# A change to a kernel

A Trainium2 kernel in raw Bass. Each change is traced through the code before it is run; then its result is given, and at the end why.

## The inputs

From the reference program:

~~~python
kernel_name = 'mk_flamingo_gated_d2_seqx_r8_715ac1'
~~~

The reference program's inputs, by name, type and shape:

~~~text
x: float32 [8, 128, 256]
ctx_2048: float32 [8, 128, 256]
g_xattn: float32 [2]
g_ffn: float32 [2]
L0_xattn_Wq: float32 [256, 256]
L0_xattn_bq: float32 [256]
L0_xattn_Wk: float32 [256, 256]
L0_xattn_bk: float32 [256]
L0_xattn_Wv: float32 [256, 256]
L0_xattn_bv: float32 [256]
L0_xattn_Wo: float32 [256, 256]
L0_xattn_bo: float32 [256]
L0_ffn_router_w: float32 [256, 8]
L0_ffn_gate_w: float32 [8, 256, 512]
L0_ffn_up_w: float32 [8, 256, 512]
L0_ffn_down_w: float32 [8, 512, 256]
L1_xattn_q_w: float32 [256, 256]
L1_xattn_q_b: float32 [256]
L1_xattn_k_w: float32 [256, 256]
L1_xattn_k_b: float32 [256]
L1_xattn_v_w: float32 [256, 256]
L1_xattn_v_b: float32 [256]
L1_xattn_k_img_w: float32 [256, 256]
L1_xattn_k_img_b: float32 [256]
L1_xattn_v_img_w: float32 [256, 256]
L1_xattn_v_img_b: float32 [256]
L1_xattn_o_w: float32 [256, 256]
L1_xattn_o_b: float32 [256]
L1_xattn_norm_q_w: float32 [256]
L1_xattn_norm_k_w: float32 [256]
L1_xattn_norm_k_img_w: float32 [256]
L1_ffn_ln1_w: float32 [256]
L1_ffn_ln2_w: float32 [256]
L1_ffn_wq: float32 [256, 2048]
L1_ffn_wk: float32 [256, 2048]
L1_ffn_wv: float32 [256, 2048]
L1_ffn_wo: float32 [2048, 256]
L1_ffn_gate_w: float32 [16, 256]
L1_ffn_eg_w: float32 [16, 176, 256]
L1_ffn_eu_w: float32 [16, 176, 256]
L1_ffn_ed_w: float32 [16, 256, 176]
L1_ffn_sg_w: float32 [352, 256]
L1_ffn_su_w: float32 [352, 256]
L1_ffn_sd_w: float32 [256, 352]
~~~

## The kernel

This version passes the check below. Parts that the changes do not touch are left out, as marked.

~~~python
from contextlib import ExitStack
import concourse.bass as bass
from concourse import mybir
F32 = mybir.dt.float32
F32R = mybir.dt.float32r
BF16 = mybir.dt.bfloat16
ALU = mybir.AluOpType
ACT = mybir.ActivationFunctionType
AX = mybir.AxisListType
B, S, D = 8, 128, 256
P = 128
T = B * S
C = D // P
XH, XD = 16, 16
AH, AD = 16, 128
E0, I0 = 8, 512
E1, I1, SI = 16, 176, 352
TOPK = 6
HALF = T // 2
NEG = -3.0e38
LN_EPS, RMS_EPS = 1e-5, 1e-6
HT = P // XD
CTX = 4
SLOTS = T // P + E0 - 1
EW = 2 * C * I0 + I0 // P * D
# ... lines 26 to 31 stand in the diff
    def __init__(self, eng, sem):
        self.eng, self.sem, self.base, self.n = eng, sem, 0, 0
    def link(self, ins):
        self.n += 1
        ins.then_inc(self.sem, 1)
        self.eng.wait_ge(self.sem, self.base + self.n)
# ... lines 38 to 40 left out
def after(eng, sem, n):
    if isinstance(n, int) and n <= 0:
        return
    eng.wait_ge(sem, n)
def build(nc, ctx_d, x_d, wx_d, vec_d, col_d, gate_d, rw0_d, rw1_d, moe0_d, moe1_d, attn_d, attnv_d, out_d):
    stack = ExitStack()
    with stack:
        def sb(name, shape, dt=F32, where=None):
            return (where or stack).enter_context(nc.sbuf_tensor(name, shape, dt))
        def sem(name):
            return stack.enter_context(nc.semaphore(name))
        PS = stack.enter_context(nc.psum_tensor("PS", [P, 8, 512], F32))
# ... lines 53 to 61 left out
        rank8 = sb("rank8", [P, E0])
        rw = sb("rw", [P, C, E0 + E1])
        tile_starts = sb("tile_starts", [P, B])
        upto = sb("upto", [P, E0, E0])
        earlier = sb("earlier", [P, P])
        ones = sb("ones", [P, P])
        tile_ids = sb("tile_ids", [P, SLOTS])
# ... lines 69 to 81 left out
        def vec(name):
            return vecs[:, VEC.index(name), :]
        def col(name, c):
            return cols[:, COL.index(name), c:c + 1]
        w0 = ExitStack()
        WE = sb("WE", [P, E0, EW], where=w0)
        FX = sb("FX", [P, B, D], where=w0)
        rT = sb("rT", [P, C, T], where=w0)
        class Xb:
            def __init__(m, n, where):
# ... lines 92 to 101 left out
                if n == 0:
                    m.cT = [buf(f"cT{i}", C, S) for i in range(CTX)]
                    m.v17 = buf("v17", 3, XH, XD + 1)
                else:
                    m.sq = buf("sq", C, S)
        a = ExitStack()
# ... lines 108 to 121 stand in the diff
        route = sb("route", [P, B, E0], where=e)
        rexp = sb("rexp", [P, B, E0], where=e)
        hot = sb("hot", [P, B + 2, E0], where=e)
        sums_to = [sb(f"sums_to{n}", [P, 4 + B, E0], where=e) for n in (2, 4, 8)]
        rmax = sb("rmax", [P, B], where=e)
        rfirst = sb("rfirst", [P, B], where=e)
        place = sb("place", [P, B + 1, E0], where=e)
        more_than = sb("more_than", [P, E0, E0], where=e)
        tiles_of = sb("tiles_of", [P, E0], where=e)
        ends = sb("ends", [P, E0], where=e)
        starts = sb("starts", [P, E0], where=e)
        below = sb("below", [P, SLOTS, E0], where=e)
        posf = sb("posf", [P, B], where=e)
        pos = sb("pos", [P, B], mybir.dt.uint32, e)
        exf = sb("exf", [P, SLOTS], where=e)
# ... lines 137 to 142 stand in the diff
        tT = sb("tT", [P, C, T], where=l1)
        tTh = sb("tTh", [P, C, T], F32R, l1)
        tTl = sb("tTl", [P, C, T], F32R, l1)
        Z = sb("Z", [P, B, D], where=l1)
# ... lines 147 to 190 left out
        xs_d = nc.dram_tensor("xs_d", (SLOTS * P, D), F32).ap()
        ys_d = nc.dram_tensor("ys_d", (SLOTS * P, D), F32).ap()
# ... lines 193 to 201 left out
        class Xs:
            def __init__(s, n):
# ... lines 204 to 214 left out
                s.ctx_in = [sem(f"x{n}_ctx_in{i}") for i in range(CTX)]
        class f1:
# ... lines 217 to 233 left out
            w_in = [sem(f"f1_w_in{i}") for i in range(2)]
# ... lines 235 to 237 left out
            g_done = sem("f1_g_done")
            u_done = sem("f1_u_done")
# ... lines 240 to 249 left out
        class Es:
            n_done, n_last, lg_done, ex_done, hot_done, place_done, pos_done = (
                sem("e_" + k) for k in ("n_done", "n_last", "lg_done", "ex_done", "hot_done", "place_done", "pos_done"))
            w_in, zero_in, scattered, ctx_in = (sem("e_" + k) for k in ("w_in", "zero_in", "scattered", "ctx_in"))
            gathered = [sem(f"e_gathered{b}") for b in range(B)]
            kv_done, kv_free, kms_done, krs_done = (sem("e_" + k) for k in ("kv_done", "kv_free", "kms_done", "krs_done"))
            k1_ready, kt_done, kt_free = (sem("e_" + k) for k in ("k1_ready", "kt_done", "kt_free"))
            xs_in = [sem("e_xs_in0"), sem("e_xs_in1")]
# ... lines 258 to 263 stand in the diff
        n_done, n_last, thi_done = (sem("n_" + k) for k in ("n_done", "n_last", "thi_done"))
        aw_in = [sem("aw_in0"), sem("aw_in1")]
        av_in, av_split = sem("av_in"), sem("av_split")
        aw_split, ring_done, ring_act, ring_dve, ahi_done = (
# ... lines 268 to 270 left out
        def pool_wait(pool, sm_, n):
            after(pool, sm_, n)
            if not isinstance(n, int):
                pool.sem_inc(pool_turns, 1)
        def barrier(eng, k):
            eng.drain().then_inc(phase_end, 1)
            eng.wait_ge(phase_end, 5 * k)
        def fill(n, bank):
            for _ in range(n):
                nc.tensor.matmul(PS[:, bank, :], zeros[:, 0:P], zeros[:, :], start=True, stop=True)
# ... lines 281 to 311 left out
        def head_product(pe, h, par, which, half, si, cs=range(C)):
            w, out = which * D, PS[:, si % 4, :]
            for c in cs:
# ... lines 315 to 326 left out
        def router_product(b):
            for c in range(C):
                m = nc.tensor.matmul(PS[:, 2, b * E0:(b + 1) * E0], rT[:, c, b * S:(b + 1) * S], rw[:, c, 0:E0], start=(c == 0), stop=(c == C - 1))
            return m
        def xattn_pe(pe, L):
            s, m_ = xs[L], xbs[L]
            half_of = {"K": (0, 0), "VQ"[1 - L]: (0, D), "VQ"[L]: (1, 0), "O": (1, D)}
            def weights(name, c, a0, a1):
                half, w0 = half_of[name]
                return WX[L][:, half, c, w0 + a0:w0 + a1]
# ... lines 337 to 352 left out
            def columns(name, b, src):
                out = bank(name, b)
                for o in range(C):
                    for c in range(C):
                        m = nc.tensor.matmul(out[:, o * P:(o + 1) * P], weights(name, c, o * P, (o + 1) * P), src[:, c, :], start=(c == 0), stop=(c == C - 1))
                m.then_inc(s.turn_done, 1)
            def rows(name, b, src):
                out = bank(name, b)
                for c in range(C):
                    m = nc.tensor.matmul(out[:, 0:D], src[:, c, :], weights(name, c, 0, D), start=(c == 0), stop=(c == C - 1))
                m.then_inc(s.turn_done, 1)
            def keys(b):
                pe.wait_ge(s.ctx_in[b % CTX], 16 * (b // CTX + 1))
# ... lines 366 to 421 left out
            def routed_turn(b):
                if b < MOST:
                    pe.wait_ge(Es.n_done, b + 1)
                else:
                    pe.wait_ge(Es.n_last, b - MOST + 1)
                rows_to_columns("F", b, FX[:, b, :])
            def input_turn(b):
                if b < MOST:
                    pe.wait_ge(n_done, b + 1)
                else:
                    pe.wait_ge(n_last, b - MOST + 1)
                rows_to_columns("F", b, FX[:, b, :])
            if L == 0:
# ... lines 435 to 437 left out
                for n in steps():
# ... lines 439 to 463 left out
                    if has(n + 2) and n not in (-2, 0):
                        rows("V", n + 2, m_.cT[(n + 2) % CTX])
# ... lines 466 to 488 left out
            pe.wait_ge(Es.kv_free, 2 * B)
            pe.wait_ge(Es.kt_free, B)
            fill(4, 7)
# ... lines 492 to 532 left out
        def split_lo(lo, src, hi):
            return nc.vector.tensor_tensor(lo, src, hi.bitcast(F32), ALU.subtract)
        def xattn_act(act, L):
# ... lines 536 to 539 left out
            def copy(name, b, dst, n):
                nc.scalar.activation(dst, turn(name, b)[:, 0:n], ACT.Copy).then_inc(s.act_free, 1)
            def columns(name, b, dst):
                copy(name, b, dst[:, :, :].rearrange("p c s -> p (c s)"), D)
# ... lines 544 to 564 left out
                part = m_.prob[b % 2][:, 8 * g:8 * g + 8, :]
                nc.scalar.activation(part, part, ACT.Exp, scale=q_scale[:, b:b + 1] if L else XD ** -0.5).then_inc(s.exp_done, 1)
            def pt(b, i):
                copy(f"P{i}", b, m_.probT[:, 4 * i:4 * i + 4, :].rearrange("p t s -> p (t s)"), 4 * S)
# ... lines 569 to 579 stand in the diff
            def routed(b):
                nc.scalar.activation(rT[:, :, b * S:(b + 1) * S], turn("F", b)[:, 0:D].rearrange("p (c s) -> p c s", c=C), ACT.Copy).then_inc(s.act_free, 1)
            if L == 0:
                for n in steps():
# ... lines 584 to 587 left out
                    if has(n - 1):
                        columns("cxT", n - 1, m_.cxT)
# ... lines 590 to 609 left out
                    if n == -1:
                        columns("xT", 2, m_.xT)
# ... lines 612 to 614 left out
                    if has(n + 3) and n != -1:
                        columns("xT", n + 3, m_.xT)
                return
            for n in steps():
                if has(n + 2):
                    queries(n + 2)
                if has(n - 1):
                    columns("cxT", n - 1, m_.cxT)
# ... lines 623 to 625 left out
                if has(n + 3):
                    columns("xT", n + 3, m_.xT)
# ... lines 628 to 641 left out
        EARLY, MOST, FIRST = B // 2, B - 2, 2
        X_PARTS = [(0, FIRST), (FIRST, EARLY), (EARLY, B)]
        POWERS = [("ln1", 0, FIRST), ("ln1", FIRST, EARLY), *(("ln1", b, b + 1) for b in range(EARLY, B)), ("ln2", 0, EARLY), ("ln2", EARLY, MOST), ("ln2", MOST, MOST + 1), ("ln2", MOST + 1, B), ("ln3", 0, FIRST), ("ln3", FIRST, EARLY), ("ln3", EARLY, B),
                  ("ln4", 0, B)]
        INPUTS = [(0, 2), (2, 4), (4, MOST), (MOST, MOST + 1), (MOST + 1, B)]
        def group(norm, b):
            return [(n, b0) for n, b0, b1 in POWERS if n == norm and b0 <= b < b1][0]
        def power(pool, norm, b0=0):
            use = [(n, a) for n, a, _ in POWERS].index((norm, b0))
# ... lines 651 to 653 left out
        def powered(dve, norm, b0=0):
            dve.wait_ge(rstd_done, 1 + [(n, a) for n, a, _ in POWERS].index((norm, b0)))
# ... lines 656 to 665 left out
        def input_rows(eng, b):
            eng.wait_ge(in_power_done, 1 + [b0 <= b < b1 for b0, b1 in INPUTS].index(True))
            eng_ = nc.gpsimd if b < MOST else nc.vector
            eng_.tensor_scalar(FX[:, b, :], X[:, b, :], mv[:, b, 0:1], in_rstd[:, b:b + 1], ALU.subtract, ALU.mult).then_inc(n_done if b < MOST else n_last, 1)
        def input_high(act, b):
            act.wait_ge(xs[1].turn_done, turn_no[1]["F", b] + 1)
            for c in range(C):
                m = nc.scalar.activation(tTh[:, c, b * S:(b + 1) * S], turn_bank(1, "F", b)[:, c * P:(c + 1) * P], ACT.Copy, scale=col("ln1", c))
            m.then_inc(thi_done, 1)
        def input_low(dve, b):
            dve.wait_ge(thi_done, b + 1)
            for c in range(C):
                m = nc.vector.scalar_tensor_tensor(out=tTl[:, c, b * S:(b + 1) * S], in0=turn_bank(1, "F", b)[:, c * P:(c + 1) * P], scalar=col("ln1", c),
                                                   in1=tTh[:, c, b * S:(b + 1) * S].bitcast(F32), op0=ALU.mult, op1=ALU.subtract)
# ... lines 680 to 685 left out
        def ln_scale(out, src, b, eng=None):
            return (eng or nc.vector).tensor_scalar(out, src, mv[:, b, 0:1], rstd[:, b:b + 1], ALU.subtract, ALU.mult)
        def xattn_dve(dve, L, ch, rest_of_rows=None):
# ... lines 689 to 695 left out
            def softmax(b, g):
# ... lines 697 to 700 left out
                nc.vector.tensor_tensor(m_.prob[b % 2][:, 8 * g:8 * g + 8, :], sc, m8.unsqueeze(2).broadcast_to([P, 8, S]), ALU.subtract).then_inc(s.sub_done, 1)
# ... lines 702 to 789 left out
        def xattn_pool(pool, L):
# ... lines 791 to 800 left out
            def masked_keys(b):
                if b >= 2:
                    pool.wait_ge(s.scores_done, 2 * (b - 2) + 2)
                pool.wait_ge(Es.kt_free, KEYS.index(b) + 1)
# ... lines 805 to 849 left out
        def xattn_sp(sp):
            s = xs[0]
            def load(b):
                if b >= CTX:
                    sp.wait_ge(s.turn_done, turn_no[0]["V", b - CTX] + 1)
                sp.dma_start(xb0.cT[b % CTX][:, :, :], ctx_d[b]).then_inc(s.ctx_in[b % CTX], 16)
            def expert_weights(e):
                sp.dma_start(WE[:, e, :], moe0_d[e]).then_inc(Es.w_in, 16)
            def weights(i, half):
                sp.dma_start(WX[i][:, half, :, :], wx_d[i, half]).then_inc(wx_in[i][half], 16)
# ... lines 860 to 874 left out
            sp.dma_start(rw[:, :, 0:E0], rw0_d).then_inc(late_in, 16)
            sp.dma_start(rw[:, :, E0:E0 + E1], rw1_d).then_inc(late_in, 16)
# ... lines 877 to 884 left out
            sp.dma_start(xs_d.rearrange("(j p) n -> p j n", p=P), zeros[:, 0:D].bitcast(F32).unsqueeze(1).broadcast_to([P, SLOTS, D])).then_inc(Es.zero_in, 16)
        def column_bank(b):
            return PS[:, 4 + b % 4, 0:D].rearrange("p (c s) -> p c s", c=C)
        def loop_tiles(eng, body, j0=0, last=0):
# ... lines 889 to 908 left out
        def moe_pe(pe):
# ... lines 910 to 935 left out
            def product(u, half, par, mat, opening=False):
# ... lines 937 to 944 left out
                m.then_inc((s.g_done, s.u_done)[mat], 1)
# ... lines 946 to 975 left out
            def tile(j, par, cnt):
                pe.wait_ge(s.w_split, 4 * j + 2)
                for half in range(2):
                    u = 2 * j + half
                    for mat in range(2):
                        if not (is_first(j) and half == 0):
                            product(u, half, par, mat)
                        if is_first(j) and half and mat == 0:
                            logits_back()
                    if half and is_last_tile(j):
                        sums_in_rows(0)
                        down_in_rows(u - 1, 0, par, 4 * j + 4)
                    elif half:
                        down(u - 1, 0, par, 4 * j + 4)
                    elif not is_first(j):
                        down(u - 1, 1, 1 - par, 4 * j)
                if isinstance(j, int) and j == SJ - 2:
                    pe.wait_ge(s.cw_done, 1)
                    for b in range(B):
                        m = nc.tensor.transpose(PS[0:E1, 2 + b // 4, b % 4 * S:(b % 4 + 1) * S], cw[:, b, :], ident[:, :])
                    m.then_inc(s.ct_done, 1)
# ... lines 997 to 999 left out
        def moe_act(act):
# ... lines 1001 to 1007 left out
            for half in range(2):
                for c in range(C):
                    act.wait_ge(s.t_done, C * half + c + 1)
                    nc.scalar.activation(tTh[:, c, half * HALF:(half + 1) * HALF], tT[:, c, half * HALF:(half + 1) * HALF], ACT.Copy).then_inc(s.thi, 1)
            def tile(j, par, cnt):
                for half in range(2):
                    if is_first(j) and half:
                        act.wait_ge(s.lg_out, 1)
                        nc.scalar.activation(pr[:, :, :], lg[:, :, :], ACT.Exp).then_inc(s.ex_done, 1)
                    u = 2 * j + half
                    act.wait_ge(s.g_done, u + 1)
                    after(act, s.a_done, u - 1)
                    nc.scalar.activation(act_s[half][:, :], PS[:, 0, :], ACT.Silu).then_inc(s.silu_done, 1)
                    if is_first(j) and half == 0:
                        act.wait_ge(s.lgt_done, 1)
                        nc.scalar.activation(lgT[:, :], PS[:, 3, 0:2 * S], ACT.Copy).then_inc(s.lgt_ready, 1)
                    if is_last_tile(j):
                        act.wait_ge(s.d_done, u - 1)
                        for c in range(C):
                            nc.scalar.activation(yT[:, c, half * HALF:(half + 1) * HALF], acc(half, c), ACT.Copy).then_inc(s.y_out, 1)
                    act.wait_ge(s.h_done, u + 1)
                    after(act, s.d_done, u - 1)
                    nc.scalar.activation(hhh[half][:, :], hh[half][:, :], ACT.Copy).then_inc(s.hi_done, 1)
                if isinstance(j, int) and j == SJ - 2:
                    act.wait_ge(s.ct_done, 1)
                    for half in range(2):
                        nc.scalar.activation(cwT[:, half * HALF:(half + 1) * HALF], PS[0:E1, 2 + half, :], ACT.Copy).then_inc(s.cwt_ready, 1)
            loop_tiles(act, tile, 0, 1)
        def moe_dve(dve, ch):
# ... lines 1037 to 1039 left out
            def unit(u, half, shared, loads=None):
                dve.wait_ge(s.u_done, u + 1)
# ... lines 1042 to 1053 left out
                split_lo(hhl[half][:, :], hh[half][:, :], hhh[half][:, :]).then_inc(s.lo_done, 1)
            def logits():
# ... lines 1056 to 1059 left out
                v.tensor_tensor(lg[:, :, :].rearrange("p (g k) e -> p g k e", k=2), scores, most.unsqueeze(3).broadcast_to([P, 4, 2, E1]), ALU.subtract).then_inc(s.lg_out, 1)
# ... lines 1061 to 1076 left out
            def weights():
                ch.link(v.tensor_reduce(red[:, :], wk[:, :, :], AX.X, ALU.add))
                ch.link(v.reciprocal(red[:, :], red[:, :]))
                v.tensor_tensor(cw[:, :, :], wk[:, :, :], wide(red[:, :]), ALU.mult).then_inc(s.cw_done, 1)
            for half in range(2):
                dve.wait_ge(wo_done, AH + half)
                for k, c in enumerate((1, 0)):
                    after(dve, s.sq_done, (2 * half + 1) * k)
# ... lines 1085 to 1089 left out
            for half in range(2):
# ... lines 1091 to 1094 left out
                for c in range(C):
                    dve.wait_ge(s.thi, C * half + c + 1)
                    split_lo(tTl[:, c, cols_], tT[:, c, cols_], tTh[:, c, cols_]).then_inc(s.tlo, 1)
            for u, steps_ in enumerate(((logits,), (probabilities, largest), (chosen, weights), (), (), ())):
# ... lines 1099 to 1104 left out
        def moe_pool(pool):
            s = f1
            def split(j, par, a0, a1, k):
                nc.gpsimd.tensor_copy(wh[par][:, a0:a1], wraw[par][:, a0:a1]).then_inc(s.w_split, 1)
                pool_wait(pool, s.w_split, 4 * j + k + 1)
                nc.gpsimd.tensor_tensor(wl[par][:, a0:a1], wraw[par][:, a0:a1], wh[par][:, a0:a1].bitcast(F32), ALU.subtract).then_inc(s.w_split, 1)
            def tile(j, par, cnt):
                pool_wait(pool, s.w_in[par], 16 * cnt + 16)
                early = isinstance(j, int) and j < 2
                if not early:
                    pool_wait(pool, s.u_done, 2 * j - 2)
                split(j, par, 0, 2 * D, 0)
                if not early:
                    pool_wait(pool, s.d_done, 2 * j - 2)
                split(j, par, 2 * D, 3 * D, 2)
# ... lines 1120 to 1125 left out
        def moe_sp(sp):
            s = f1
            def weights(j):
                after(sp, s.w_split, 4 * j - 4)
                sp.dma_start(wraw[j % 2][:, :], moe1_d[j]).then_inc(s.w_in[j % 2], 16)
            def token_weights(r):
                j, (e0, left) = r + SJ, divmod(r * P, I1)
                cut = min(I1 - left, P)
                after(sp, s.h_done, 2 * j - 2 if r > 1 else 0)
# ... lines 1135 to 1139 left out
            for j in range(SJ + 2):
                weights(j)
# ... lines 1142 to 1144 left out
            for r in range(J1 - SJ):
                token_weights(r)
                if r + SJ + 2 < J1:
                    weights(r + SJ + 2)
        def slots(eng, body):
            for j in range(3):
                body(j, j % 2, (j - 3) // 2 if j % 2 else (j - 4) // 2)
            pairs = (SLOTS - 5) // 2
            with eng.Fori(0, pairs) as i:
                body(2 * i + 3, 1, i)
                body(2 * i + 4, 0, i)
            for j in (SLOTS - 2, SLOTS - 1):
                body(j, j % 2, pairs)
        def is_last(j):
            return isinstance(j, int) and j == SLOTS - 1
        def is_first(j):
            return isinstance(j, int) and j == 0
        def is_second(j):
            return isinstance(j, int) and j == 1
        def tile_rows(d, j):
            return d.rearrange("(j p) n -> j p n", p=P)[bass.ds(j, 1), :, :].rearrange("a p n -> (a p) n")
        def ffn_pe(pe):
# ... lines 1167 to 1189 stand in the diff
            pe.wait_ge(s.perm_done, 1)
            for c in range(C):
                for b in range(B):
                    m = nc.tensor.matmul(PS[:, 5, c * P:(c + 1) * P], FX[:, b, c * P:(c + 1) * P], perm[:, b, :], start=(b == 0), stop=(b == B - 1))
            m.then_inc(s.xt_done, 1)
            keys_values(3)
            def columns(par, loads):
                pe.wait_ge(s.xs_in[par], 16 * loads)
# ... lines 1198 to 1207 stand in the diff
                for k in range(I0 // P):
                    m = nc.tensor.transpose(PS[:, 4, k * P:(k + 1) * P], hs[:, k * P:(k + 1) * P], ident[:, :])
                m.then_inc(s.ht_done, 1)
            def down(j, par):
                e = pe.value_load(ex[0:1, bass.ds(j, 1)], min_val=0, max_val=E0 - 1)
                pe.wait_ge(s.ht_ready, j + 1)
                w = WE[:, bass.ds(e, 1), 2 * C * I0:EW].rearrange("p a (k n) -> p (a k) n", n=D)
                for k in range(I0 // P):
# ... lines 1216 to 1239 stand in the diff
            pe.wait_ge(s.w_in, 16 * E0)
# ... lines 1241 to 1257 stand in the diff
                nc.scalar.activation(K1[:, KEYS[i], :], PS[:, i % 4, 0:D], ACT.Copy).then_inc(Es.kt_free, 1)
        def ffn_act(act):
            s = Es
            act.wait_ge(s.lg_done, 1)
            nc.scalar.activation(rexp[:, :, :].rearrange("p b e -> p (b e)"), PS[:, 2, 0:B * E0], ACT.Exp, scale=-1.0).then_inc(s.ex_done, 1)
            def columns(j, par):
                act.wait_ge(s.xt_done, j + 1)
                nc.scalar.activation(xsT[par][:, :, :].rearrange("p c s -> p (c s)"), PS[:, 5, 0:D], ACT.Copy).then_inc(s.xt_ready, 1)
            def hidden_columns(j):
# ... lines 1267 to 1286 stand in the diff
                b = KEYS[i]
                m = nc.vector.scalar_tensor_tensor(out=K1[:, b, :], in0=K1[:, b, :], scalar=krs8[:, i:i + 1], in1=vec("nk1"), op0=ALU.mult, op1=ALU.mult)
            m.then_inc(Es.k1_ready, 1)
# ... lines 1290 to 1295 left out
        def ffn_dve(dve, ch):
# ... lines 1297 to 1310 left out
            ch.link(v.tensor_tensor(rexp[:, :, :], route[:, :, :], rmax[:, :].unsqueeze(2).broadcast_to([P, B, E0]), ALU.is_equal))
            ch.link(v.tensor_tensor(rexp[:, :, :], rexp[:, :, :], rank8[:, :].unsqueeze(1).broadcast_to([P, B, E0]), ALU.mult))
            ch.link(v.tensor_reduce(rfirst[:, :], rexp[:, :, :], AX.X, ALU.max))
            tokens_hot = hot[:, 1:B + 1, :]
            v.tensor_tensor(tokens_hot, rexp[:, :, :], rfirst[:, :].unsqueeze(2).broadcast_to([P, B, E0]), ALU.is_equal).then_inc(s.hot_done, 1)
# ... lines 1316 to 1321 left out
            v.tensor_copy(place[:, :, :].rearrange("p b e -> p (b e)"), PS[:, 3, 0:(B + 1) * E0]).then_inc(s.place_read, 1)
            dve.wait_ge(s.place_read, 1)
            ch.link(v.tensor_tensor(more_than[:, :, :], place[:, B, :].unsqueeze(2).broadcast_to([P, E0, B]),
                                    tile_starts[:, :].unsqueeze(1).broadcast_to([P, E0, B]), ALU.is_gt))
            ch.link(v.tensor_reduce(tiles_of[:, :], more_than[:, :, :], AX.X, ALU.add))
            ch.link(v.tensor_tensor(more_than[:, :, :], upto[:, :, :], tiles_of[:, :].unsqueeze(1).broadcast_to([P, E0, E0]), ALU.mult))
            ch.link(v.tensor_reduce(starts[:, :], more_than[:, :, :], AX.X, ALU.add))
            ch.link(v.tensor_tensor(place[:, 0:B, :], place[:, 0:B, :], starts[:, :].unsqueeze(1).broadcast_to([P, B, E0]), ALU.add))
# ... lines 1330 to 1335 left out
            ch.link(v.tensor_tensor(below[:, :, :], ends[:, :].unsqueeze(1).broadcast_to([P, SLOTS, E0]),
                                    tile_ids[:, :].unsqueeze(2).broadcast_to([P, SLOTS, E0]), ALU.is_le))
            ch.link(v.tensor_reduce(exf[:, :], below[:, :, :], AX.X, ALU.add))
            ch.link(v.tensor_scalar(exf[:, :], exf[:, :], float(E0 - 1), None, ALU.min))
            v.tensor_copy(ex[:, :], exf[:, :]).then_inc(s.experts_done, 1)
            def keys_values(i0, i1, done=True):
                for i in range(i0, i1):
                    b = KEYS[i]
                    dve.wait_ge(s.kv_done, i + 1)
                    v.tensor_tensor(K1[:, b, :], kv_bank(i)[:, 0:D], vec("bk1"), ALU.add).then_inc(s.kv_free, 1)
                    v.tensor_tensor(V1[:, b, :, 0:XD], kv_bank(i)[:, D:2 * D].rearrange("p (h d) -> p h d", d=XD),
                                    vec("bv1").rearrange("p (h d) -> p h d", d=XD), ALU.add).then_inc(s.kv_free, 1)
                    dve.wait_ge(s.kv_free, 2 * i + 1)
                    m = mean_square(K1[:, b, :], kjunk[:, :], kms8[:, i:i + 1])
                    if i < i1 - 1 or not done:
                        ch.link(m)
                if done:
                    m.then_inc(s.kms_done, 1)
            def output_rows(j, par, stores):
# ... lines 1355 to 1375 stand in the diff
            pool.wait_ge(s.n_last, B - MOST)
            pool.wait_ge(s.zero_in, 16)
# ... lines 1378 to 1393 stand in the diff
                    power(pool, "ln3", FIRST)
        def ffn_sp(sp):
            s = Es
            def load(j, par):
                sp.dma_start(xs_s[par][:, :], tile_rows(xs_d, j)).then_inc(s.xs_in[par], 16)
            def store(j, par):
                sp.wait_ge(s.y_ready, j + 1)
                sp.dma_start(tile_rows(ys_d, j), y_s[par][:, :]).then_inc(s.y_out[par], 16)
            def tile(j, par, i):
                if not is_first(j) and not (isinstance(j, int) and j + 2 >= SLOTS):
                    sp.wait_ge(s.xt_done, j + 1)
                    load(j + 2, par)
                if not is_first(j):
                    store(j - 1, 1 - par)
            sp.wait_ge(s.lg_done, 1)
            rest = B - CTX
# ... lines 1410 to 1415 stand in the diff
            store(SLOTS - 1, (SLOTS - 1) % 2)
        PRE_RING, PER_RING, PRE_RA, PRE_RD, PER_R = 8, 12, 6, 2, 6
        LOOPS = (AH - 4) // 4
        def attn_pe(pe):
# ... lines 1420 to 1423 left out
            def pairs(lhs, rhs, half, si):
                for t in range(4):
                    a0 = half * HALF + t * S
                    m = nc.tensor.matmul(PS[:, si % 4, t * S:(t + 1) * S], lhs[:, a0:a0 + S], rhs[:, a0:a0 + S], start=True, stop=True)
# ... lines 1428 to 1517 left out
        def attn_act(act):
            def copy(dst, half, r, si, done):
                act.wait_ge(ring_done, r + 1)
                nc.scalar.activation(dst[:, half * HALF:(half + 1) * HALF], PS[:, si % 4, :], ACT.Copy).then_inc(done, 1)
# ... lines 1522 to 1527 left out
            def values(k, place, r, si):
                act.wait_ge(ring_done, r + 1)
                nc.scalar.activation(v4[:, place:place + 2, 2 * k * S:(2 * k + 2) * S].rearrange("p s (t d) -> p s t d", d=AD),
                                     PS[:, si % 4, :].rearrange("p (t s d) -> p s t d", s=2, d=AD), ACT.Copy).then_inc(ring_act, 1)
# ... lines 1532 to 1562 left out
        def attn_dve(dve, ch):
# ... lines 1564 to 1567 left out
            def low_part(h, half, si):
                dve.wait_ge(ahi_done, 2 * h + half + 1)
                cols = slice(half * HALF, (half + 1) * HALF)
                split_lo(oTl[:, cols], PS[:, si % 4, :], oTh[:, cols]).then_inc(ring_dve, 1)
# ... lines 1572 to 1612 left out
        def attn_pool(pool):
            def split(h, par, dst, src, n, k):
                nc.gpsimd.tensor_copy(ah[par][:, dst:dst + n], araw[par][:, src:src + n]).then_inc(aw_split, 1)
                pool_wait(pool, aw_split, 4 * h + k + 1)
                nc.gpsimd.tensor_tensor(al[par][:, dst:dst + n], araw[par][:, src:src + n], ah[par][:, dst:dst + n].bitcast(F32), ALU.subtract).then_inc(aw_split, 1)
            def value_weights(m):
                pool_wait(pool, av_in, 16 * m + 16)
                if isinstance(m, int) and m == 1:
                    pool_wait(pool, ring_done, PRE_RING)
                elif not (isinstance(m, int) and m == 0):
                    pool_wait(pool, ring_done, PRE_RING + (2 * m - 3) * PER_RING + 10)
                nc.gpsimd.tensor_copy(avh[:, :, :], avraw[:, :, :]).then_inc(av_split, 1)
                pool_wait(pool, av_split, 2 * m + 1)
                nc.gpsimd.tensor_tensor(avl[:, :, :], avraw[:, :, :], avh[:, :, :].bitcast(F32), ALU.subtract).then_inc(av_split, 1)
            def head(h, par, cnt, first=False, pair=None):
                pool_wait(pool, aw_in[par], 16 * cnt + 16)
                if not first:
                    pool_wait(pool, ring_done, PRE_RING + (h - 2) * PER_RING - 4)
# ... lines 1631 to 1633 left out
                if not first:
                    pool_wait(pool, wo_done, h - 1)
# ... lines 1636 to 1657 left out
        def attn_sp(sp):
            def load(par, src):
                sp.dma_start(araw[par][:, :], src).then_inc(aw_in[par], 16)
            def load_values(m):
                after(sp, av_split, 2 * m)
                sp.dma_start(avraw[:, :, :].rearrange("p c n -> p (c n)"), attnv_d[bass.ds(m, 1), :, :].rearrange("a p n -> (a p) n")).then_inc(av_in, 16)
            def load_heads(i):
                for par in range(2):
                    sp.wait_ge(aw_split, 4 * (2 * i + par) - 4)
                    load(par, attn_d[bass.ds(2 * i + par, 1), :, :].rearrange("a p n -> (a p) n"))
            sp.wait_ge(Es.d_done, SLOTS)
# ... lines 1669 to 1688 left out
        def _(pool):
# ... lines 1690 to 1694 left out
            gp.affine_select(out=earlier[:, :], in_=earlier[:, :], compare_op=ALU.is_ge, fill=0.0, base=-1,
                             pattern=[[1, P]], channel_multiplier=-1).then_inc(pool_chain, 1)
            gp.affine_select(out=ident[:, :], in_=ident[:, :], compare_op=ALU.not_equal, fill=1.0, base=0,
                             pattern=[[-1, P]], channel_multiplier=1).then_inc(const_done, 1)
            gp.affine_select(out=head_rows[:, :], in_=head_rows[:, :], compare_op=ALU.is_ge, fill=0.0, base=0,
                             pattern=[[-XD, HT]], channel_multiplier=1).then_inc(const_done, 1)
            pool.wait_ge(const_done, 2)
            gp.affine_select(out=head_rows[:, :], in_=head_rows[:, :], compare_op=ALU.is_ge, fill=0.0, base=XD - 1,
                             pattern=[[XD, HT]], channel_multiplier=-1).then_inc(const_done, 1)
            xattn_pool(pool, 0)
            power(pool, "ln2", MOST)
            power(pool, "ln2", MOST + 1)
# ... lines 1707 to 1732 left out
        def _(dve):
# ... lines 1734 to 1764 left out
            xattn_dve(dve, 0, ch, row_stats_of)
            barrier(dve, 1)
            ffn_dve(dve, ch)
            for b in range(B - 1):
# ... lines 1769 to 1775 stand in the diff
                    for k in range(FIRST):
                        ln_scale(xb1.xn[k][:, :], X[:, k, :], k).then_inc(xs[1].ln_done, 1)
            def last_rows():
                add_experts(dve, ch, B - 1)
# ... lines 1780 to 1787 left out
def kernel(**inputs):
# ... lines 1789 to 1792 left out
    def columns(m):
        return m.reshape(C, P, -1).transpose(1, 0, 2)
    def cross(k, v, q, o):
        return np.stack([columns(np.concatenate([m.T for m in two], axis=1)) for two in ((k, v), (q, o))])
    def expert_tiles(gate, up, down, J):
        pad = ((0, J * P - gate.shape[0]), (0, 0))
        g, u, d = (np.pad(m, pad) for m in (gate, up, down))
        cols = [m.reshape(J, P, C, P).transpose(0, 3, 2, 1).reshape(J, P, D) for m in (g, u)]
        return np.concatenate(cols + [d.reshape(J, P, D)], axis=2)
    def by_partition(w):
        return w.reshape(E0, -1, P, w.shape[2]).transpose(0, 2, 1, 3).reshape(E0, P, -1)
    heads = [a["L1_ffn_" + k].reshape(C, P, AH, AD).transpose(2, 1, 0, 3).reshape(AH, P, D) for k in ("wq", "wk")]
    arrays = {
# ... lines 1806 to 1814 left out
        "rw0": columns(a["L0_ffn_router_w"]),
        "rw1": columns(a["L1_ffn_gate_w"].T),
# ... lines 1817 to 1830 left out
~~~

## The check

Each version is built for the chip and then run in the instruction-level simulator with its race detector on. The run must end, and the outputs must be finite and agree with the reference within bounds. A version can fail by a data race, a semaphore race, a deadlock, NaN or inf, wrong values, a read of memory that it has not written, or a refusal by the build. The simulator fills memory that was never written with NaN and refuses most reads of bytes that still belong to an earlier tile. The race detector takes semaphore waits and drains, with what follows from them, as order. Queue order serves between TensorE's matmuls and transposes, except in the row-tile case below; on another engine it does not order a compute instruction's write after an earlier compute instruction's read, whatever the distance. It also counts as data races, when nothing orders them, two engines on one PSUM bank and 32-partition quadrant, reads included; two matmuls from different row tiles of one tiling mode into one bank and quadrant; and two Pool instructions in which different Q7 cores both read or both write the same 16 partitions, the cores being counted from each operand's start partition. A wait on an engine's compute instruction covers its earlier compute instructions. Most reads of SBUF or PSUM bytes last written under another tensor's name are refused, padding included.

## Change 1, to the kernel above

~~~diff
--- before.py
+++ after.py
@@ -26,6 +26,7 @@
 SJ = -(-SI // P)
 J1 = SJ + E1 * I1 // P
 KEYS = [*range(B - CTX, B), *range(B - CTX)]
+KVN = 5
 VEC = ["bv0", "bo0", "bk1", "bv1", "bo1", "nk1"]
 COL = ["bk0", "bq0", "bq1", "nq1", "ln1", "ln2"]
 class Chain:
@@ -108,14 +109,10 @@
         xb0 = Xb(0, a)
         a.close()
         e = ExitStack()
-        xs_s = [sb(f"xs_s{i}", [P, D], where=e) for i in range(2)]
-        xsT = [sb(f"xsT{i}", [P, C, P], where=e) for i in range(2)]
+        xsT = [sb(f"xsT{i}", [P, C, P], F32R, e) for i in range(2)]
         gs2 = sb("gs", [P, 2, I0], where=e)
         gs = [gs2[:, i, :] for i in range(2)]
         perm = gs2[:, :, :].rearrange("p a n -> p (a n)").rearrange("p (b s) -> p b s", b=B)
-        hs = sb("hs", [P, I0], where=e)
-        hT = sb("hT", [P, I0 // P, P], where=e)
-        y_s = [sb(f"y_s{i}", [P, D], where=e) for i in range(2)]
         kms8 = sb("kms8", [P, B], where=e)
         krs8 = sb("krs8", [P, B], where=e)
         kjunk = sb("kjunk", [P, D], where=e)
@@ -137,6 +134,13 @@
         ex = sb("ex", [P, SLOTS], mybir.dt.int32, e)
         K1 = sb("K1", [P, B, D], where=e)
         V1 = sb("V1", [P, B, XH, XD + 1], where=e)
+        xsTl = [sb(f"xsTl{i}", [P, C, P], F32R, e) for i in range(2)]
+        wgh = [sb(f"wgh{i}", [P, C, I0], F32R, e) for i in range(2)]
+        xs_s = [sb(f"xs_s{i}", [P, D], where=e) for i in range(2)]
+        hs = sb("hs", [P, I0], where=e)
+        hT = sb("hT", [P, I0 // P, P], where=e)
+        y_s = [sb(f"y_s{i}", [P, D], where=e) for i in range(2)]
+        wgl = [sb(f"wgl{i}", [P, C, I0], F32R, e) for i in range(2)]
         e.close()
         w0.close()
         l1 = ExitStack()
@@ -258,6 +262,8 @@
             y_out = [sem("e_y_out0"), sem("e_y_out1")]
             xt_done, xt_ready, g_done, u_done, silu_done = (sem("e_" + k) for k in ("xt_done", "xt_ready", "g_done", "u_done", "silu_done"))
             place_read, ids_done, perm_done, h_ready, ht_done, ht_ready, d_done, y_ready = (sem("e_" + k) for k in ("place_read", "ids_done", "perm_done", "h_ready", "ht_done", "ht_ready", "d_done", "y_ready"))
+            xt_low, w_high = sem("e_xt_low"), sem("e_w_high")
+            w_low = [sem(f"e_w_low{i}") for i in range(2)]
             sums_done, experts_done, zeroed = sem("e_sums_done"), sem("e_experts_done"), sem("e_zeroed")
         z_done = sem("z_done")
         in_stats, in_power_done = sem("in_stats"), sem("in_power_done")
@@ -569,11 +575,13 @@
             act.wait_ge(bias_done, 1 + L)
             if L:
                 for b in range(2):
+                    if KEYS.index(b) >= KVN:
+                        key_columns(act, KEYS.index(b), KEYS.index(b) + 1)
                     act.wait_ge(Es.kt_free, KEYS.index(b) + 1)
                     for odd in range(2):
                         m = nc.scalar.activation(m_.k2T[b][:, :, odd, :], K1[:, b, :].rearrange("p (c s) -> p c s", c=C), ACT.Copy, scale=pair_rows[:, odd:odd + 1])
                     m.then_inc(s.keys_done, 1)
-                key_columns(act, MOST, B)
+                key_columns(act, KVN + 1, B)
                 nc.scalar.activation(warm[:, 0:1], mhalf[:, 0:1], ACT.Exp)
             def value_rows_back(n):
                 copy("oT", n, m_.oT[:, :, :].rearrange("p k s -> p (k s)"), 4 * S)
@@ -1167,23 +1175,24 @@
             s = Es
             pe.wait_ge(xs[0].act_free, reads_no[0]["F", B - 1])
             router_product(B - 1).then_inc(s.lg_done, 1)
-            def keys_values(i):
+            def keys_values(i, cs=range(C)):
                 b = KEYS[i]
-                after(pe, s.kv_free, 2 * i - 4 if i < MOST else 0)
-                for c in range(C):
+                after(pe, s.kv_free, 2 * i - 4 if i < KVN else 0)
+                for c in cs:
                     src = xb0.cT[b % CTX][:, c, :] if i < CTX else rT[:, c, b * S:(b + 1) * S]
                     m = nc.tensor.matmul(kv_bank(i), src, WX[1][:, 0, c, :], start=(c == 0), stop=(c == C - 1))
-                m.then_inc(s.kv_done, 1)
+                if c == C - 1:
+                    m.then_inc(s.kv_done, 1)
             nc.tensor.matmul(PS[:, 6, 0:P], ones[:, :], earlier[:, :], start=True, stop=True).then_inc(s.ids_done, 1)
             pe.wait_ge(wx_in[1][0], 16)
             pe.wait_ge(wx_in[1][1], 16)
-            keys_values(0)
-            fill(2, 0)
+            keys_values(0, (0,))
             pe.wait_ge(s.hot_done, 1)
             pl = PS[:, 3, 0:(B + 1) * E0].rearrange("p (b e) -> p b e", e=E0)
             nc.tensor.matmul(pl, earlier[:, :], hot[:, 1:, :], start=True, stop=False)
             pe.wait_ge(s.sums_done, 1)
             nc.tensor.matmul(pl, ones[:, :], sums_to[2][:, 3:, :], start=False, stop=True).then_inc(s.place_done, 1)
+            keys_values(0, (1,))
             keys_values(1)
             pe.wait_ge(s.place_read, 1)
             keys_values(2)
@@ -1198,10 +1207,17 @@
                 for c in range(C):
                     m = nc.tensor.transpose(PS[:, 5, c * P:(c + 1) * P], xs_s[par][:, c * P:(c + 1) * P], ident[:, :])
                 m.then_inc(s.xt_done, 1)
-            def up(e, par, mat, done):
-                w = WE[:, bass.ds(e, 1), mat * C * I0:(mat + 1) * C * I0].rearrange("p a (c n) -> p (a c) n", c=C)
+            def up(j, par, mat, done):
+                out = PS[:, 2 * mat + par, :]
                 for c in range(C):
-                    m = nc.tensor.matmul(PS[:, 2 * mat + par, :], xsT[par][:, c, :], w[:, c, :], start=(c == 0), stop=(c == C - 1))
+                    pe.wait_ge(s.w_high, 4 * j + 2 * mat + c + 1)
+                    nc.tensor.matmul(out, xsT[par][:, c, :], wgh[mat][:, c, :], start=(c == 0), stop=False)
+                    if mat == 0 and c == 0:
+                        pe.wait_ge(s.xt_low, j + 1)
+                    nc.tensor.matmul(out, xsTl[par][:, c, :], wgh[mat][:, c, :], start=False, stop=False)
+                for c in range(C):
+                    pe.wait_ge(s.w_low[(mat + c) % 2], 2 * j + mat + 1)
+                    m = nc.tensor.matmul(out, xsT[par][:, c, :], wgl[mat][:, c, :], start=False, stop=(c == C - 1))
                 m.then_inc(done, 1)
             def turn_hidden(j):
                 pe.wait_ge(s.h_ready, j + 1)
@@ -1216,24 +1232,23 @@
                     m = nc.tensor.matmul(PS[:, 6 + par, 0:D], hT[:, k, :], w[:, k, :], start=(k == 0), stop=(k == I0 // P - 1))
                 m.then_inc(s.d_done, 1)
             def tile(j, par, i):
-                e = pe.value_load(ex[0:1, bass.ds(j, 1)], min_val=0, max_val=E0 - 1)
                 pe.wait_ge(s.xt_ready, j + 1)
-                up(e, par, 0, s.g_done)
+                up(j, par, 0, s.g_done)
                 if is_first(j):
-                    up(e, par, 1, s.u_done)
+                    up(j, par, 1, s.u_done)
                     pe.wait_ge(s.ctx_in, 16 * C)
-                    keys_values(4)
+                    keys_values(4, (0,))
                     turn_hidden(0)
-                    keys_values(5)
+                    keys_values(4, (1,))
                     down(0, 0)
-                    pe.wait_ge(s.kv_free, 2 * MOST)
+                    pe.wait_ge(s.kv_free, 2 * KVN)
                     columns(1, 1)
                     return
                 if not is_second(j):
                     turn_hidden(j - 1)
                 if not is_last(j):
                     columns(1 - par, i + 3 - par)
-                up(e, par, 1, s.u_done)
+                up(j, par, 1, s.u_done)
                 if not is_second(j):
                     down(j - 1, 1 - par)
             pe.wait_ge(s.experts_done, 1)
@@ -1241,17 +1256,24 @@
             slots(pe, tile)
             turn_hidden(SLOTS - 1)
             down(SLOTS - 1, (SLOTS - 1) % 2)
-            for i in range(MOST, B):
+            for i in range(KVN, B):
+                if i == B - 1:
+                    pe.wait_ge(s.y_ready, SLOTS - 1)
                 keys_values(i)
             for i in range(B):
-                if i == MOST:
+                if i == KVN:
                     pe.wait_ge(s.kt_free, 3)
                     fill(15, 2)
-                pe.wait_ge(s.k1_ready, 1 if i < MOST else 2)
+                pe.wait_ge(s.k1_ready, 1 if i < KVN else 2)
                 after(pe, s.kt_free, i - 3)
                 for c in range(C):
                     m = nc.tensor.transpose(PS[:, i % 4, c * P:(c + 1) * P], K1[:, KEYS[i], c * P:(c + 1) * P], ident[:, :])
                 m.then_inc(s.kt_done, 1)
+        def expert_columns(e, mat, c):
+            a0 = (mat * C + c) * I0
+            return WE[:, bass.ds(e, 1), a0:a0 + I0].rearrange("p a n -> p (a n)")
+        def low_weights(eng, e, mat, c, done):
+            eng.tensor_tensor(wgl[mat][:, c, :], expert_columns(e, mat, c), wgh[mat][:, c, :].bitcast(F32), ALU.subtract).then_inc(done, 1)
         def key_columns(act, i0, i1):
             for i in range(i0, i1):
                 act.wait_ge(Es.kt_done, i + 1)
@@ -1267,20 +1289,39 @@
                 act.wait_ge(s.ht_done, j + 1)
                 nc.scalar.activation(hT[:, :, :].rearrange("p k s -> p (k s)"), PS[:, 4, :], ACT.Copy).then_inc(s.ht_ready, 1)
             def tile(j, par, i):
+                e = None if is_last(j) else expert(j + 1)
                 act.wait_ge(s.g_done, j + 1)
                 nc.scalar.activation(gs[par][:, :], PS[:, par, :], ACT.Silu).then_inc(s.silu_done, 1)
                 if is_first(j):
+                    weights(e, 0)
+                    act.wait_ge(s.u_done, 1)
+                    weights(e, 1)
                     hidden_columns(0)
-                elif not is_second(j):
+                    columns(1, 1)
+                    return
+                if not is_second(j):
                     hidden_columns(j - 1)
                 if not is_last(j):
                     columns(j + 1, 1 - par)
+                    weights(e, 0)
+                    act.wait_ge(s.u_done, j + 1)
+                    weights(e, 1)
+            def expert(j):
+                return act.value_load(ex[0:1, bass.ds(j, 1)], min_val=0, max_val=E0 - 1)
+            def weights(e, mat):
+                for c in range(C):
+                    nc.scalar.activation(wgh[mat][:, c, :], expert_columns(e, mat, c), ACT.Copy).then_inc(s.w_high, 1)
+            act.wait_ge(s.experts_done, 1)
+            act.wait_ge(s.w_in, 16 * E0)
+            e = expert(0)
+            weights(e, 0)
+            weights(e, 1)
             columns(0, 0)
             slots(act, tile)
             hidden_columns(SLOTS - 1)
-            key_columns(act, 0, MOST)
+            key_columns(act, 0, KVN)
         def kv_bank(i):
-            return PS[:, (1, 7, 3)[i % 3] if i < MOST else 4 + i - MOST, :]
+            return PS[:, (1, 7, 3)[i % 3] if i < KVN else (4, 5, 7)[i - KVN], :]
         def normalise_keys(dve, i0, i1, group):
             dve.wait_ge(Es.krs_done, group)
             for i in range(i0, i1):
@@ -1355,21 +1396,50 @@
                 dve.wait_ge(s.d_done, j + 1)
                 after(dve, s.y_out[par], 16 * stores)
                 v.tensor_copy(y_s[par][:, :], PS[:, 6 + par, 0:D]).then_inc(s.y_ready, 1)
+            def low_columns(j, par):
+                dve.wait_ge(s.xt_ready, j + 1)
+                split_lo(xsTl[par][:, :, :].rearrange("p c s -> p (c s)"), PS[:, 5, 0:D], xsT[par][:, :, :].rearrange("p c s -> p (c s)")).then_inc(s.xt_low, 1)
+            def expert(j):
+                return dve.value_load(ex[0:1, bass.ds(j, 1)], min_val=0, max_val=E0 - 1)
+            def low_gates(j, e):
+                for c in range(C if is_first(j) else 1):
+                    dve.wait_ge(s.w_high, 4 * j + c + 1)
+                    low_weights(v, e, 0, c, s.w_low[c])
+            def low_ups(j, e):
+                for c in range(0 if is_first(j) else 1, C):
+                    dve.wait_ge(s.w_high, 4 * j + c + 3)
+                    low_weights(v, e, 1, c, s.w_low[1 - c])
             def tile(j, par, i):
+                e = None if is_last(j) else expert(j + 1)
+                if not is_first(j) and not is_last(j):
+                    low_columns(j + 1, 1 - par)
                 dve.wait_ge(s.u_done, j + 1)
                 dve.wait_ge(s.silu_done, j + 1)
                 v.tensor_tensor(hs[:, :], gs[par][:, :], PS[:, 2 + par, :], ALU.mult).then_inc(s.h_ready, 1)
+                if not is_last(j):
+                    low_gates(j + 1, e)
                 if is_first(j):
-                    keys_values(4, MOST)
+                    keys_values(4, KVN)
                     output_rows(0, 0, 0)
-                    normalise_keys(dve, 0, MOST, 1)
-                elif not is_second(j):
+                    low_columns(1, 1)
+                    low_ups(1, e)
+                    normalise_keys(dve, 0, KVN, 1)
+                    return
+                if not is_second(j):
                     output_rows(j - 1, 1 - par, i + 1)
-            keys_values(0, 4, False)
+                if not is_last(j):
+                    low_ups(j + 1, e)
+            dve.wait_ge(s.experts_done, 1)
+            e = expert(0)
+            low_gates(0, e)
+            keys_values(0, 1, False)
+            low_columns(0, 0)
+            low_ups(0, e)
+            keys_values(1, 4, False)
             slots(dve, tile)
             output_rows(SLOTS - 1, (SLOTS - 1) % 2, (SLOTS - 1) // 2)
             dve.wait_ge(s.kms_done, 1)
-            keys_values(MOST, B)
+            keys_values(KVN, B)
         def ffn_pool(pool):
             s = Es
             pool.wait_ge(s.n_done, MOST)
@@ -1378,16 +1448,28 @@
             pool.wait_ge(s.pos_done, 1)
             for b in range(B):
                 nc.gpsimd.indirect_dma_start(xs_d, bass.IndirectOffsetOnAxis(pos[:, b:b + 1], 0), FX[:, b, :], None).then_inc(s.scattered, 16)
+            def low_parts(j):
+                e = pool.value_load(ex[0:1, bass.ds(j, 1)], min_val=0, max_val=E0 - 1)
+                pool_wait(pool, s.w_high, 4 * j + 2)
+                low_weights(nc.gpsimd, e, 0, 1, s.w_low[1])
+                pool_wait(pool, s.w_high, 4 * j + 3)
+                low_weights(nc.gpsimd, e, 1, 0, s.w_low[1])
+            def tile(j, par, i):
+                if not is_last(j):
+                    low_parts(j + 1)
+                if is_first(j):
+                    keys_power(0, KVN, 1)
             def keys_power(b0, b1, group):
                 pool.wait_ge(s.kms_done, group)
                 nc.gpsimd.tensor_tensor(krs8[:, b0:b1], kms8[:, b0:b1], mhalf[:, b0:b1], ALU.pow).then_inc(s.krs_done, 1)
-            keys_power(0, MOST, 1)
+            pool.wait_ge(s.experts_done, 1)
+            slots(pool, tile)
             for par in range(2):
                 pool.wait_ge(s.y_out[par], 16 * ((SLOTS + 1 - par) // 2))
             for b in range(B):
                 nc.gpsimd.indirect_dma_start(FX[:, b, :], None, ys_d, bass.IndirectOffsetOnAxis(pos[:, b:b + 1], 0)).then_inc(s.gathered[b], 16)
                 if b == FIRST:
-                    keys_power(MOST, B, 2)
+                    keys_power(KVN, B, 2)
                 if b == FIRST + 1:
                     power(pool, "ln3")
                 if b == FIRST + 3:
@@ -1410,6 +1492,7 @@
             for c in range(C):
                 sp.dma_start(rT[:, c, 0:rest * S].rearrange("p (b s) -> p b s", b=rest), ctx_d[0:rest, :, c, :].rearrange("b p s -> p b s")).then_inc(s.ctx_in, 16)
             sp.wait_ge(s.scattered, 16 * B)
+            sp.wait_ge(s.kv_done, CTX)
             load(1, 1)
             load(2, 0)
             slots(sp, tile)
@@ -1769,7 +1852,7 @@
                 add_experts(dve, ch, b)
                 if b == FIRST - 1:
                     moments(ch, 0, FIRST)
-                    normalise_keys(dve, MOST, B, 2)
+                    normalise_keys(dve, KVN, B, 2)
                 if b == EARLY - 1:
                     moments(ch, FIRST, EARLY)
                     powered(dve, "ln3")
~~~

### Trace

1. The hunks in order.
 - KVN = 5 is added. SLOTS = 8 + 8 - 1 = 15, MOST = 6, C = 2.
 - Scope `e`: xsT becomes F32R; xs_s, hs, hT and y_s move behind V1; xsTl, wgh and wgl are new.
 - New semaphores: xt_low, w_high, and w_low[0] and w_low[1].
 - xattn_act: key columns are taken around KVN.
 - ffn_pe: key product 0 is split around the place matmuls (bank 1 around bank 3), and the bank 0 fill goes. `up` becomes a three-term split product; product 4 is split around turn_hidden(0); the tail uses banks 4, 5, 7.
 - Helpers expert_columns and low_weights. ffn_act writes wgh and raises w_high.
 - ffn_dve writes xsTl and part of wgl. ffn_pool writes the rest of wgl and takes keys_power into its slots.
 - ffn_sp waits kv_done 4 before load(1, 1). The last normalise_keys starts at KVN.

2. Layout. Is a new buffer on top of live bytes? xs_s[1], hs and hT are guarded: load(1,1) follows `sp.wait_ge(s.kv_done, CTX)`, and hs is first written after DVE's keys_values(1, 4), which waits kv_done 4. wgh and wgl are written before the key products have read cT. The Xb sizes are left out, so whether wgl lies clear of cT cannot be settled. The space total cannot be formed either.

3. Banks of the key products. Product 0 opens bank 1 with c = 0, bank 3 is then used, and c = 1 closes bank 1. The Trainium skill's PSUM page says first_mm clears only its own bank, so the partial sum survives. Product 4 goes to bank 7 (index 4 % 3 = 1) after kv_free 4, which covers both reads of product 1. Tile 1 uses banks 1 and 3 only after `pe.wait_ge(s.kv_free, 2 * KVN)` = 10. In the tail, product 5 on bank 4 follows the ht_ready 15 wait in down(14). Product 6 on bank 5 follows xt_low 15. Product 7 on bank 7 follows y_ready 14, which covers the read of down(13). All close.

4. Bank 5 between the column transposes. Could PE overwrite it while DVE subtracts? Tile j calls columns(1 - par) only after up(j, par, 0), which waits xt_low j+1, the increment on DVE's read of bank 5 for tile j. ACT's read ended at xt_ready j+1. Closed. ACT's next write of xsT[par] is two tiles later, behind the matmuls of tile j.

5. w_high. ACT alone raises it: 1 to 4 for tile 0, 5 and 6 after g_done 1, 7 and 8 after u_done 1. PE waits 4j + 2*mat + c + 1, so tile 0 waits 1, 2, 3, 4 and tile 14 waits 57 to 60. ACT loads before the slots and in tiles 0 to 13, 15 loads of 4 = 60. Counts agree. The rewrite of wgh[0] follows g_done j+1, at which PE has finished reading it. The PE group had waited for both low halves of matrix 0, so their readers had finished too. WE is read by DVE and Pool after w_high, which follows ACT's `w_in` wait.

6. w_low counts. PE waits `s.w_low[(mat + c) % 2], 2 * j + mat + 1`:
 - mat 0, c 0: w_low[0] >= 2j+1
 - mat 0, c 1: w_low[1] >= 2j+1
 - mat 1, c 0: w_low[1] >= 2j+2
 - mat 1, c 1: w_low[0] >= 2j+2
 DVE in tile 0: low_gates gives w_low[0] = 1 and w_low[1] = 1; low_ups gives w_low[1] = 2 for c 0 and w_low[0] = 2 for c 1. From tile 1 on DVE raises only w_low[0], twice per tile, and Pool raises only w_low[1], twice per tile. Totals come to 30 each, as tile 14 needs.

7. So w_low[1] has two producers: DVE for tile 0 and Pool from tile 1. Is Pool's first increment ordered after DVE's second? Pool enters slots after experts_done. Its first body is low_parts(1): `pool_wait(pool, s.w_high, 4 * j + 2)` = 6, then the subtraction into wgl[0][:, 1] raising w_low[1]. w_high 6 comes from ACT's weights(e, 0) in tile 0, which waits only `act.wait_ge(s.g_done, j + 1)` = 1. g_done 1 is raised by up(0, 0, 0), whose waits are w_high 1 and 2, xt_low 1, w_low[0] >= 1 and w_low[1] >= 1.

8. What do those imply about DVE's low_ups(0)? DVE runs low_gates(0), keys_values(0, 1), low_columns(0, 0), low_ups(0). xt_low 1 comes from low_columns, which is before low_ups; w_low[0] and w_low[1] at 1 come from low_gates. Nothing on the chain DVE -> g_done 1 -> ACT -> w_high 6 -> Pool waits for the subtraction of up column 0. That subtraction's own wait is only w_high 3, and no wait before Pool's first increment makes Pool follow it.

9. Consequence. At tile 0, mat 1, c 0, PE waits w_low[1] >= 2. Value 2 can be DVE's gate increment plus DVE's up increment, or DVE's gate increment plus Pool's tile 1 gate increment. In the second case PE would read wgl[1][:, 0] before DVE wrote it. ACT's u_done 1 wait guards only weights(e, 1), so only Pool's second increment is ordered (w_high 7). Pool's first is ordered neither with DVE's second increment nor with PE's wait for 2. The likely timing has DVE first, since ACT must do a Silu and two copies, but that is speed and not a wait. The engines are independent processors, as the Trainium skill's architecture page says.

10. Could an earlier Pool wait supply the order? The Pool waits before slots are n_done, n_last, zero_in, pos_done and experts_done, all earlier than low_ups(0). None helps.

11. Other places. Deadlock over tile 0: ACT gives w_high 5 and 6, waits u_done 1, gives 7 and 8, then waits ht_done 1. DVE writes hs, waits w_high 5, then waits kv_done 5, which PE raises after turn_hidden(0). PE's down(0) gets ht_ready 1, DVE output_rows follows, and PE's kv_free 10 is met. SP's kv_done 4 needs no slot. No cycle. keys_power(0, 5, 1) waits kms_done 1 from DVE's keys_values(4, KVN), and the Pool work DVE and PE need for tile 1 comes before it.

12. Key columns: ACT takes 0 to 4 in ffn, then index 5 for b = 1 (KEYS.index(1) = 5), then 6 and 7. This is in order and complete. The fill into bank 2 follows kt_free 3, after ACT read index 2.

13. Weighing. Counts, banks and buffer reuse close, apart from the unseen cT layout. The one open fault is w_low[1]: the wait for 2 at tile 0 can be met by increments of DVE or Pool that nothing orders. It is present in the wait graph on every schedule, and a detector that takes only waits and drains as order should report it as a semaphore race. The unordered read of wgl[1][:, 0] is its data side and comes through the same wait. The forecast is a semaphore race.

Verdict before the run: it fails with a semaphore race (chance of passing: 13 in 100).

### Result

The version failed with a semaphore race.

~~~text
SemaphoreRace: Pool (I-504) increments semaphore 233:e_w_low1 from 2 to 3 and is not ordered after PE (I-3147)'s wait for it >= 2, which can be met by DVE (I-6180) (incremented it to 2) and also by this update: on hardware the wait may pass after either.
~~~

## Trying a fix

Steps 7 to 9 found this fault: Pool I-504 takes `e_w_low1` from 2 to 3, unordered with DVE I-6180's increment to 2 and PE I-3147's wait. Pool must wait for 2 before `slots`; `low_parts(1)` makes its first increment, so one wait suffices.

~~~diff
--- before.py
+++ after.py
@@ -1464,4 +1464,5 @@
                 nc.gpsimd.tensor_tensor(krs8[:, b0:b1], kms8[:, b0:b1], mhalf[:, b0:b1], ALU.pow).then_inc(s.krs_done, 1)
             pool.wait_ge(s.experts_done, 1)
+            pool.wait_ge(s.w_low[1], 2)
             slots(pool, tile)
             for par in range(2):
~~~

Both DVE increments of `w_low[1]` now precede every Pool increment, so the value 2 means both of DVE's parts. No count changes. DVE's `low_ups(0, e)` needs ACT's `w_high` and `xt_ready` and PE's first key product, none of which needs Pool past its scatters, so no cycle appears. `w_low[0]` has DVE alone. The main remaining risk is the placement of `wgl` and the space total, which rest on left-out lines. Chance of passing: 81 in 100.

The patched version passed the check.

The run confirms that the race is gone and, under this check, that the layout and space total raise no fault; the patched version was not run on a chip. The patch cures the fault with no more order than needed: Pool waits for DVE's two increments, not for PE. It gives up only the chance that Pool's first subtraction for tile 1 runs before or beside DVE's subtraction of up column 0 for tile 0, the one that takes `w_low[1]` to 2.

## Why change 1 failed

A wait for at least a count is safe from a further increment when that increment is ordered after the wait, or after the increments that the wait counted. The rule is the check's, and the patch uses its second form. Before the change neither `w_low` nor its low parts existed. The Trainium skill's page "Trainium Architecture — The Big Picture" says that engines run in parallel and synchronise only through semaphores, so a chip is exposed too.

The trace in hindsight. Steps 7 to 9 decided it, and they hold. Recounted, 2 + 14 * 2 = 30 increments on each of w_low[0] and w_low[1], and 15 * 4 = 60 on w_high, as steps 5 and 6 say. Step 2 rested on the left-out Xb layout and stayed open; the patched version, with the same layout, shows under this check that the new buffers fit and raise no reported fault. The data side named in step 9 goes with the same added wait: the value 2 now means that both of DVE's parts are written.

To carry over. When more than one engine increments a semaphore, check for each wait for at least a count that every increment which the wait does not count is ordered after that wait, or after the increments that it counts.
